# Layer norm, LoRA mixture-of-experts feed-forward, and causal rotary attention

A Trainium2 kernel in raw Bass, and a series of changes to it. Each change is traced through the code, then its result is given.

The kernel runs `ffn(0)`, then attention over `PAIRS` = 8 head pairs, then `ffn(1)`, on 2048 tokens held as four chunks of 512. Every engine has its own instruction stream, and only named semaphores with running counts order the streams. To keep precision on PE, a value is split into a high F32R copy and the remainder that `low` subtracts, and `product` adds three matmuls of these parts. In `ffn_chunk` the hidden width is walked in `HT` = 6 tiles: PE forms up and gate products for two routed branches `j`, ACT applies Silu, DVE multiplies into `hid`, and the two branches are added into the single buffer `mixed`. ACT and Pool (DVE for the 64-row last tile) turn `mixed` into `mixed_h` and `mixed_l`, which have two slots chosen by `m % 2` and are read by PE's `down`.

## The inputs

The reference program's inputs, by name, type and shape:

~~~text
L0_attn_x: float32 [2, 1024, 256]
L0_attn_wq: float32 [256, 16, 128]
L0_attn_wk: float32 [256, 16, 128]
L0_attn_wv: float32 [256, 16, 128]
L0_attn_wo: float32 [16, 128, 256]
L0_ffn_gate_w: float32 [8, 256]
L0_ffn_w_up: float32 [704, 256]
L0_ffn_w_gate: float32 [704, 256]
L0_ffn_w_down: float32 [256, 704]
L0_ffn_up_A: float32 [8, 16, 256]
L0_ffn_up_B: float32 [8, 704, 16]
L0_ffn_gate_A: float32 [8, 16, 256]
L0_ffn_gate_B: float32 [8, 704, 16]
L0_ffn_down_A: float32 [8, 16, 704]
L0_ffn_down_B: float32 [8, 256, 16]
~~~

## The kernel

This version passes the check below. Parts that the changes do not touch are left out, as marked.

~~~python
from contextlib import ExitStack
import numpy as np
import concourse.bass as bass
from concourse import mybir
ALU = mybir.AluOpType
ACT = mybir.ActivationFunctionType
AX = mybir.AxisListType
F32 = mybir.dt.float32
F32R = mybir.dt.float32r
BF16 = mybir.dt.bfloat16
U32 = mybir.dt.uint32
I32 = mybir.dt.int32
ds = bass.ds
P = 128
BATCH, SEQ, D = 2, 1024, 256
TOKENS = BATCH * SEQ
TILES = TOKENS // P
SEQ_TILES = SEQ // P
KT = D // P
CHUNK = 512
CHUNKS = TOKENS // CHUNK
CT = CHUNK // P
HEADS, HD = 16, 128
PAIRS = HEADS // 2
EXPERTS, RANK, HIDDEN = 8, 16, 704
ER = EXPERTS * RANK
FULL = HIDDEN // P
TAIL = HIDDEN - FULL * P
HT = FULL + 1
ALPHA = 2.0
EPS = 1e-5
SCALE = 1.0 / float(np.sqrt(np.float32(HD)))
MASKED = -1e30
HUGE = 3.0e38
BASE_TILES = 2 * FULL + 1
LORA_TILES = 2 * FULL + 2
OFF_A = 0
OFF_ROUTE = OFF_A + KT * 2 * ER
OFF_BASE = OFF_ROUTE + KT * EXPERTS
OFF_LORA = OFF_BASE + KT * BASE_TILES * P
OFF_DOWN_A = OFF_LORA + LORA_TILES * P
OFF_DOWN = OFF_DOWN_A + HT * ER
OFF_DOWN_B = OFF_DOWN + HT * D
FFN_COLS = OFF_DOWN_B + D
EARLY_SPLITS = 6
PIECES = 5
PIECE = FFN_COLS // PIECES
SPLITS = 2 * PIECES
SPLIT = FFN_COLS // SPLITS
assert SPLIT * SPLITS == FFN_COLS
MASK_ROWS = 4 * EXPERTS
ROUTE_CHAIN, ROUTE_MAX, ROUTE_SHIFTED, ROUTE_SUMMED = 12, 6, 7, 8
EX_M1, EX_CM1, EX_M2, EX_CM2, EX_C1, EX_C2 = range(6)
EX_COLS = 6 * P
BU, BG, L0, L1, D1, D2, OUT0, OUT1 = range(8)
SPREAD_BANKS = [BU, D1, D2, BU, D1, D2]
LN_BANKS = [(BU, BG), (L0, L1), (D1, D2), (OUT0, OUT1)]
LOGIT_BANKS = [BU, BG, D2, BU]
TURNED_BANKS = [D1, D1, D1, OUT0]
T_BANK, PV_BANK = 4, 6
MISC_BANKS = [1, 3, 7, 3, 7, 7, 7, 7]
UNITS = 4
STEPS = UNITS * SEQ_TILES
T_LAG, PV_LAG, OUT_LAG = 2, 5, 8
ROPE_LAG = 2
DRAIN_STEPS = OUT_LAG + 1
EARLY_NORMS = 3
STATS_AT, STATS_STEP = [-11, -6, 6], [1, 1, 0]
NORM_AT, TURN_AT = [-1, 2, 7], [2, 3, 8]
SPLIT_AT, DRAIN_SPLITS = 3, 5
GROUPS_AT = [0, 1, 2, 3, 4, 6, 8, 10]
UNIT_GROUPS = 12
KINDS = ["v", "k", "q", "o"]
RAW_OF = {"k": 0, "q": 1, "v": 2, "o": 2}
def tile_groups(i):
    first = 1 - i % 2
# ... lines 77 to 82 left out
def build(nc, x_in, ffn_w, expand_w, attn_w, rope_w, out):
    with ExitStack() as ctx:
        def sem(name):
            return ctx.enter_context(nc.semaphore(name))
        def sbuf(stack, name, shape, dt=F32):
            return stack.enter_context(nc.sbuf_tensor(name, shape, dt))
# ... lines 89 to 99 left out
        ps = ctx.enter_context(nc.psum_tensor("ps", [P, 8, 512], F32))
# ... lines 101 to 199 left out
        hid_done = sem("hid_done")
        hid_high = sem("hid_high")
        hid_ready = sem("hid_ready")
        mixed_done = sem("mixed_done")
        mixed_high = sem("mixed_high")
        mixed_ready = sem("mixed_ready")
        mixed_used = sem("mixed_used")
        tail_mixed = sem("tail_mixed")
        tail_ready = sem("tail_ready")
        down_a_done = sem("down_a_done")
        dm_parts = sem("dm_parts")
        dm_raw = sem("dm_raw")
        dm_high = sem("dm_high")
# ... lines 213 to 244 left out
        def need(eng, semaphore, count):
            if not isinstance(count, int) or count > 0:
                eng.wait_ge(semaphore, count)
        def low(eng, dst, src, high):
            return eng.tensor_tensor(dst, src, high.bitcast(F32), ALU.subtract)
        def logitsT(c):
            return (base_up, base_gate)[c // 2][0:EXPERTS, c % 2, :]
        def rope_low_part(eng, index, u, k):
            eng.wait_ge(proj_high, index + 1)
            h, l = ((kT_h, kT_l), (qT_h, qT_l))[k % 2]
            cols = slice(512 * (k // 2), 512 * (k // 2) + 512)
            low(eng, l[:, u % 2, cols], rot[:, k % 2], h[:, u % 2, cols]).then_inc(proj_ready, 1)
# ... lines 257 to 272 left out
        def w_lora(w, tile):
            at = OFF_LORA + tile * P
            return w[:, at:at + P]
        def w_down_a(w, m):
            at = OFF_DOWN_A + m * ER
            return w[:, at:at + ER]
        def w_down(w, m):
            at = OFF_DOWN + m * D
            return w[:, at:at + D]
# ... lines 282 to 308 left out
        def misc_bank(t):
            return MISC_BANKS[t % SEQ_TILES] if t < STEPS else MISC_BANKS[-1]
# ... lines 311 to 339 left out
        def _(sp):
            def load_ffn():
                for n in range(PIECES):
                    at = slice(n * PIECE, (n + 1) * PIECE)
                    sp.dma_start(w_in[:, at], ffn_w[:, at]).then_inc(w_loaded[n], 16)
                sp.dma_start(expand_raw[:], expand_w).then_inc(expand_loaded, 16)
            def load(p, kind):
                sp.dma_start(w_raw[RAW_OF[kind]][:], attn_w[p, KINDS.index(kind)]).then_inc(wa_loaded[kind], 16)
            def load_pair(p):
                for kind, last, count in (("k", "k", p), ("q", "q", p), ("v", "o", p), ("o", "v", p + 1)):
# ... lines 350 to 376 left out
        def _(pool):
# ... lines 378 to 383 left out
            pool.affine_select(out=causal[:, SEQ - P:], in_=causal[:, SEQ - P:], compare_op=ALU.is_ge,
                               fill=MASKED, base=0, pattern=[[-1, P]], channel_multiplier=1)\
                .then_inc(consts_made, 1)
            def layer_norm(n, k=0):
                pool.wait_ge(ln_var, n + 1)
                pool.tensor_tensor(rstd[:, k], var_eps[:, k], minus_half[:], ALU.pow).then_inc(ln_rstd, 1)
            def split_ffn(f, n):
                pool.wait_ge(w_high, SPLITS * f + n + 1)
                at = slice(n * SPLIT, (n + 1) * SPLIT)
                low(pool, w_l[:, at], w_in[:, at], w_h[:, at]).then_inc(w_ready, 1)
            def router(f):
                pool.wait_ge(route_chain, ROUTE_CHAIN * f + ROUTE_MAX)
# ... lines 396 to 400 left out
            def ffn_chunk(g, c, f, first):
# ... lines 402 to 404 left out
                for m in range(HT):
                    rows = P if m < FULL else TAIL
                    for j in range(2 if m < FULL else 1):
                        if j == 1:
                            pool.wait_ge(hid_done, 12 * g + 2 * m + 2)
                            if m == 0:
                                need(pool, tail_ready, 2 * g)
                            else:
                                pool.wait_ge(mixed_ready, 5 * g + m)
                            pool.tensor_tensor(mixed[:], hid[:, 0], hid[:, 1], ALU.add).then_inc(mixed_done, 1)
                        pool.wait_ge(hid_high, 12 * g + 2 * m + j + 1)
                        low(pool, hid_l[0:rows, m % 2, j], hid[0:rows, j], hid_h[0:rows, m % 2, j])\
                            .then_inc(hid_ready, 1)
                        if f == 0 and not first and (m, j) == (3, 0):
                            layer_norm(c + 3)
                    if m < FULL:
                        pool.wait_ge(mixed_high, 6 * g + m + 1)
                        low(pool, mixed_l[:, m % 2], mixed[:], mixed_h[:, m % 2]).then_inc(mixed_ready, 1)
            def ffn(f):
                if f == 0:
                    for c in range(CHUNKS):
                        layer_norm(c, c % 2)
                        if c == CHUNKS - 2:
                            split_ffn(f, 0)
                else:
                    layer_norm(2 * CHUNKS + EARLY_NORMS, EARLY_NORMS % 2)
                    pool.wait_ge(y_added, 8 * PAIRS)
                pool.iota(expert_i[:], pattern=[[1, EXPERTS]], base=0, channel_multiplier=0).then_inc(route_whole, 1)
                for n in range(1 if f == 0 else DRAIN_SPLITS, EARLY_SPLITS):
                    split_ffn(f, n)
                router(f)
                for n in range(EARLY_SPLITS, SPLITS):
                    split_ffn(f, n)
                ffn_chunk(4 * f, 0, f, True)
                if f == 0:
                    ffn_chunk(1, 1, f, False)
                with pool.Fori(2 - f, CHUNKS) as c:
                    ffn_chunk(c + 4 * f, c, f, False)
            def rope_sin(index, ch):
                pool.wait_ge(proj_swapped, index + 1)
                need(pool, proj_rot, index)
                pool.tensor_tensor(rot_sin[:], swapped[:], rope[:, 1, 512 * ch:512 * ch + 512], ALU.mult)\
                    .then_inc(proj_sin, 1)
            def attention(p, first, last):
                for t in range(STEPS + (DRAIN_STEPS if last else 0)):
                    q, s = tile_at(p, t - 1)
                    if s < STEPS and not (first and t == 0):
                        n = P * (s % SEQ_TILES + 1)
                        pool.wait_ge(inv_done, STEPS * q + s + 1)
                        pool.nop(nofuse=True)
                        pool.tensor_scalar(probs[s % 4][:, 0:n], probs[s % 4][:, 0:n], inv_sum[:, s % 4:s % 4 + 1], 1.0,
                                           ALU.mult, ALU.mult).then_inc(probs_ready, 1)
                    side = side_work(p, t, first, last)
                    if side and side[0] == "proj":
                        rope_sin(side[2], side[3] // 2)
                    turn = rotation_to_end(p, t, first, last)
                    if turn:
                        rope_low_part(pool, turn[2], turn[1], turn[3])
                    if last:
                        for c in range(EARLY_NORMS):
                            if t == STEPS + STATS_AT[c] + CT * STATS_STEP[c] + 1:
                                layer_norm(2 * CHUNKS + c, c % 2)
                        if 0 <= t - STEPS - SPLIT_AT - 1 < DRAIN_SPLITS:
                            split_ffn(1, t - STEPS - SPLIT_AT - 1)
            ffn(0)
            pool.wait_ge(rope_loaded, 16)
            for k in range(4):
                rope_sin(k, k // 2)
                if k == 0:
                    layer_norm(2 * CHUNKS - 1)
            for i in range(2):
                pool.memset(pT_h[i][:, 0, 0:P].bitcast(F32), 0.0)
                last_zero = pool.memset(pT_l[i][:, 0, 0:P].bitcast(F32), 0.0)
            last_zero.then_inc(zeroed, 1)
            attention(0, True, False)
# ... lines 480 to 484 left out
        def _(act):
            def split_ffn(f, n):
                act.wait_ge(w_loaded[n // 2], 16 * (f + 1))
                at = slice(n * SPLIT, (n + 1) * SPLIT)
                act.activation(w_h[:, at], w_in[:, at], ACT.Copy).then_inc(w_high, 1)
            def keep_logits(f, c):
                act.wait_ge(logitsT_done, 4 * f + c + 1)
                act.activation(logitsT(c), ps[0:EXPERTS, LOGIT_BANKS[c], :], ACT.Copy).then_inc(logitsT_kept, 1)
            def layer_norm_high(n, c, banks=(OUT0, OUT1)):
                for kt in range(KT):
                    act.wait_ge(xn_turned, KT * n + (kt + 1))
                    act.activation(xnT_h[:, kt, chunk_cols(c)], ps[:, banks[kt], :], ACT.Copy)\
                        .then_inc(xn_high, 1)
            def ffn_chunk(g, c, f, first, turns=False):
                if turns:
                    layer_norm_high(c + 2, c - 2, (D1, D2))
                act.wait_ge(mask_turned, g + 1)
                act.activation(maskT_h[:], ps[:, BU, :], ACT.Copy).then_inc(mask_high, 1)
                for e in range(EX_C2 + 1):
                    act.wait_ge(spread_done, 6 * g + e + 1)
                    act.activation(spread[:, e], ps[:, SPREAD_BANKS[e], :], ACT.Copy).then_inc(spread_kept, 1)
                    for s in ((), (), (), (0,), (1, 2), (3,))[e]:
                        act.wait_ge(um_raw, 4 * g + s + 1)
                        act.activation(um_h[:, s], (up_act, hid)[s % 2][:, s // 2], ACT.Copy).then_inc(um_high, 1)
                for m in range(HT):
                    rows = P if m < FULL else TAIL
                    act.wait_ge(base_done, 11 * g + (2 * m + 1 if m > 0 else 2))
                    if m >= 2:
                        act.wait_ge(up_summed, 12 * g + 2 * (m - 1))
                    else:
                        need(act, up_summed, 12 * g)
                    act.activation(base_up[0:rows, m % 2], ps[0:rows, BU, :], ACT.Copy).then_inc(base_up_kept, 1)
                    if m > 0:
                        act.wait_ge(mixed_done, 5 * g + m)
                        act.activation(mixed_h[:, (m - 1) % 2], mixed[:], ACT.Copy).then_inc(mixed_high, 1)
                    for j in range(2):
                        act.wait_ge(up_summed, 12 * g + 2 * m + j + 1)
                        act.activation(up_act[0:rows, j], up_act[0:rows, j], ACT.Silu).then_inc(up_act_done, 1)
                        act.wait_ge(hid_done, 12 * g + 2 * m + j + 1)
                        act.activation(hid_h[0:rows, m % 2, j], hid[0:rows, j], ACT.Copy).then_inc(hid_high, 1)
                act.wait_ge(tail_mixed, g + 1)
                act.wait_ge(mixed_used, g + 1)
                act.activation(mixed_h[0:TAIL, FULL % 2], mixed[0:TAIL], ACT.Copy).then_inc(mixed_high, 1)
                act.wait_ge(dm_raw, g + 1)
                act.activation(dm_h[:], base_gate[:, 0], ACT.Copy).then_inc(dm_high, 1)
            def ffn(f):
                if f == 0:
                    for c in range(CHUNKS):
                        layer_norm_high(c, c, LN_BANKS[c])
                        for n in range(2 * c, 2 * c + 2):
                            split_ffn(f, n)
                        if c > 0:
                            keep_logits(f, c - 1)
                else:
                    layer_norm_high(2 * CHUNKS + EARLY_NORMS - 1, EARLY_NORMS - 1, LN_BANKS[EARLY_NORMS - 1])
                    act.wait_ge(y_added, 8 * PAIRS)
                    for c in range(EARLY_NORMS):
                        keep_logits(f, c)
                    for n in range(DRAIN_SPLITS, EARLY_SPLITS):
                        split_ffn(f, n)
                    layer_norm_high(2 * CHUNKS + EARLY_NORMS, EARLY_NORMS, LN_BANKS[EARLY_NORMS])
                keep_logits(f, CHUNKS - 1)
                for n in range(2 * CHUNKS if f == 0 else EARLY_SPLITS, SPLITS):
                    split_ffn(f, n)
                act.wait_ge(expand_loaded, 16 * (f + 1))
                act.activation(expand[:].rearrange("p a b -> p (a b)"), expand_raw[:], ACT.Copy).then_inc(expand_ready, 1)
                act.wait_ge(route_chain, ROUTE_CHAIN * f + ROUTE_SHIFTED)
                act.activation(route[:], route[:], ACT.Exp).then_inc(route_exp, 1)
                act.activation(table_scratch[:], minus_half[:, 0:1], ACT.Silu)
                ffn_chunk(4 * f, 0, f, True)
                if f == 0:
                    ffn_chunk(1, 1, f, False)
                with act.Fori(2 - f, CHUNKS) as c:
                    ffn_chunk(c + 4 * f, c, f, False, f == 0)
                if f == 0:
                    layer_norm_high(2 * CHUNKS - 2, CHUNKS - 2, (D1, D2))
            def split_pair(kind, p):
                act.wait_ge(wa_loaded[kind], 16 * (p + 1))
                if kind in "kq":
                    need(act, proj_done, 16 * p - (kind == "k"))
                elif kind == "v":
                    need(act, v_done, 8 * p)
                else:
                    need(act, y_done, 8 * p)
                act.activation(wa_h[kind][:].rearrange("p a b -> p (a b)"), w_raw[RAW_OF[kind]][:], ACT.Copy)\
                    .then_inc(wa_high[kind], 1)
            def swap_halves(index, bank):
                act.wait_ge(proj_cos, index + 1)
                need(act, proj_sin, index)
                act.activation(swapped[0:64], ps[64:128, bank, :], ACT.Copy)
                act.activation(swapped[64:128], ps[0:64, bank, :], ACT.Copy).then_inc(proj_swapped, 1)
            def rope_high(index, u, k):
                act.wait_ge(proj_rot, index + 1)
                h = (kT_h, qT_h)[k % 2]
                act.activation(h[:, u % 2, 512 * (k // 2):512 * (k // 2) + 512], rot[:, k % 2], ACT.Copy)\
                    .then_inc(proj_high, 1)
            def value_high(index, b, k, bank):
                act.wait_ge(v_done, index + 1)
                act.activation(v_h[:, b, 2 * k:2 * k + 2, :].rearrange("p a b -> p (a b)"), ps[:, bank, :],
                               ACT.Copy).then_inc(v_high, 1)
            def attention(p, first, last):
                for t in range(STEPS + (DRAIN_STEPS if last else 0)):
                    tile = tile_of_step(p, t, T_LAG + 1, first)
                    if tile:
                        q, s = tile
                        i = s % SEQ_TILES
                        half = P * (i % 2)
                        for n, (slot, count) in enumerate(tile_groups(i)):
                            act.wait_ge(turned, groups_before(q, s) + n + 1)
                            bank = T_BANK + (GROUPS_AT[i] + n) % 2
                            act.activation(pT_h[i // 2 % 2][:, slot:slot + count, half:half + P],
                                           ps[:, bank, 0:P * count].rearrange("p (a b) -> p a b", a=count),
                                           ACT.Copy).then_inc(pT_high, 1)
                    turn = rotation_to_end(p, t, first, last)
                    if turn:
                        rope_high(turn[2], turn[1], turn[3])
                    chunk = chunk_of_step(p, t, PV_LAG + 1, first)
                    if chunk:
                        u, c, index, _, _ = chunk
                        dst = oA_h[:, 256 * c:256 * c + 256] if u % 2 == 0 else oB_h[:, c % 2]
                        act.wait_ge(pv_done, index + 1)
                        act.activation(dst, ps[:, PV_BANK, 0:256], ACT.Copy).then_inc(o_high, 1)
                    side = side_work(p, t, first, last)
                    if side and side[0] == "v":
                        value_high(side[2], side[1], side[3], misc_bank(t))
                    if t < STEPS:
                        view, a, n = score_view(t % 2, t % SEQ_TILES)
                        act.wait_ge(max_done, STEPS * p + t + 1)
                        if not (first and t < 4):
                            act.wait_ge(turned, groups_through(*tile_at(p, t - 4)))
                        act.activation(probs[t % 4][:, 0:a * n].rearrange("p (a n) -> p a n", a=a), view, ACT.Exp,
                                       bias=neg_max[:, t % 4:t % 4 + 1], scale=-1.0,
                                       accum_out=row_sum[:, t % 4:t % 4 + 1]).then_inc(exp_done, 1)
                    if side and side[0] == "proj":
                        swap_halves(side[2], misc_bank(t))
                    if t == 8:
                        split_pair("o", p)
                    if t == 17 and not last:
                        split_pair("v", p + 1)
                    if t == 21 and not last:
                        split_pair("k", p + 1)
                    if t == 23 and not last:
                        split_pair("q", p + 1)
                    if last:
                        for c in range(EARLY_NORMS):
                            if t == STEPS + TURN_AT[c] + 1:
                                layer_norm_high(2 * CHUNKS + c, c, LN_BANKS[c])
                        if 0 <= t - STEPS - SPLIT_AT < DRAIN_SPLITS:
                            if t == STEPS + SPLIT_AT:
                                act.wait_ge(scores_done, STEPS * PAIRS)
                            split_ffn(1, t - STEPS - SPLIT_AT)
            ffn(0)
            act.activation(table_scratch[:], minus_half[:, 0:1], ACT.Exp)
            act.wait_ge(out_done, 2 * CHUNKS)
            for kind in "kq":
                split_pair(kind, 0)
            swap_halves(0, 0)
            for k in range(4):
                if k < 3:
                    swap_halves(k + 1, k + 1)
                rope_high(k, 0, k)
                if k == 0:
                    split_pair("v", 0)
                if k == 1:
                    layer_norm_high(2 * CHUNKS - 1, CHUNKS - 1)
            attention(0, True, False)
            with act.Fori(1, PAIRS - 1) as p:
                attention(p, False, False)
            attention(PAIRS - 1, False, True)
            ffn(1)
        @block.vector
        def _(dve):
            def layer_norm_stats(n, c, k=0):
                for tt in range(CT):
                    tile_stats(c, tt, k, tt == CT - 1)
                aggregate(n, k)
            def tile_stats(c, tt, k, is_last):
                ins = dve.bn_stats(stats[:, k, tt, :], x_sb[:, ds(CT * c + tt, 1), :].rearrange("p a d -> p (a d)"))
                if is_last:
                    ins.then_inc(ln_stats, 1)
            def aggregate(n, k):
# ... lines 666 to 671 left out
                dve.tensor_scalar(var_eps[:, k], mean_var[:, k, :, 1], EPS, None, ALU.add).then_inc(ln_var, 1)
            def layer_norm(n, c, k=0, dst=xn, ahead=0, tiles=range(CT)):
                if tiles[0] == 0:
                    dve.wait_ge(ln_rstd, n + 1)
                    need(dve, xn_turned, KT * (n - ahead))
                for tt in tiles:
                    ins = dve.tensor_scalar(dst[:, tt, :], x_sb[:, ds(CT * c + tt, 1), :].rearrange("p a d -> p (a d)"),
                                            mean_var[:, k, tt, 0:1], rstd[:, k, tt:tt + 1], ALU.subtract, ALU.mult)
                if tiles[-1] == CT - 1:
                    ins.then_inc(xn_ready, 1)
            def layer_norm_low(n, c, banks=(OUT0, OUT1)):
                for kt in range(KT):
                    dve.wait_ge(xn_high, KT * n + (kt + 1))
                    low(dve, xnT_l[:, kt, chunk_cols(c)], ps[:, banks[kt], :], xnT_h[:, kt, chunk_cols(c)])\
                        .then_inc(xnT_ready, 1)
# ... lines 687 to 756 left out
            def ffn_chunk(g, c, f, first, turns=False):
# ... lines 758 to 761 left out
                dve.wait_ge(mask_high, g + 1)
                low(dve, maskT_l[:], ps[:, BU, :], maskT_h[:]).then_inc(mask_ready, 1)
                dve.wait_ge(low_rank, 2 * g + 2)
                for s in range(4):
# ... lines 766 to 780 left out
                for m in range(HT):
# ... lines 782 to 787 left out
                    for j in range(2):
# ... lines 789 to 806 left out
                        dve.wait_ge(gate_summed, 12 * g + 2 * m + j + 1)
                        dve.tensor_tensor(hid[0:rows, j], up_act[0:rows, j], hid[0:rows, j], ALU.mult).then_inc(hid_done, 1)
                        if not first and m == 1:
                            update_x(g - 1, c - 1, (j,))
                        if f == 0 and not first:
                            norm_before(g, c, m, j)
                    if m == FULL:
                        dve.wait_ge(mixed_ready, 5 * g + 5)
                        dve.wait_ge(hid_done, 12 * g + 12)
                        dve.tensor_tensor(mixed[0:rows], hid[0:rows, 0], hid[0:rows, 1], ALU.add).then_inc(tail_mixed, 1)
                        dve.wait_ge(hid_high, 12 * g + 12)
                        low(dve, hid_l[0:rows, m % 2, 1], hid[0:rows, 1], hid_h[0:rows, m % 2, 1]).then_inc(tail_ready, 1)
                        dve.wait_ge(mixed_high, 6 * g + 6)
                        low(dve, mixed_l[0:rows, m % 2], mixed[0:rows], mixed_h[0:rows, m % 2]).then_inc(tail_ready, 1)
                dve.wait_ge(down_a_done, g + 1)
                for j in range(2):
# ... lines 823 to 828 left out
            def ffn(f):
                if f == 0:
                    dve.memset(cm_pad[:], 0.0)
                    for c in range(CHUNKS + 1):
                        if c < CHUNKS:
                            dve.wait_ge(x_loaded[c], 16)
                            if c == 0:
                                dve.wait_ge(consts_made, 5)
                            layer_norm_stats(c, c, c % 2)
                        if c > 0:
                            layer_norm(c - 1, c - 1, (c - 1) % 2, xn_of(c - 1), min(c - 1, 1))
                        if c > 1:
                            layer_norm_low(c - 2, c - 2, LN_BANKS[c - 2])
                else:
                    dve.wait_ge(y_added, 8 * PAIRS)
                    dve.nop(nofuse=True)
                    last = 2 * CHUNKS + EARLY_NORMS
                    layer_norm_stats(last, EARLY_NORMS, EARLY_NORMS % 2)
                    dve.memset(cm_pad[:], 0.0)
                    layer_norm_low(last - 1, EARLY_NORMS - 1, LN_BANKS[EARLY_NORMS - 1])
                    layer_norm(last, EARLY_NORMS, EARLY_NORMS % 2, xn_of(EARLY_NORMS), 1)
                layer_norm_low(8 * f + CHUNKS - 1, CHUNKS - 1, LN_BANKS[CHUNKS - 1])
                router(f)
                ffn_chunk(4 * f, 0, f, True)
                if f == 0:
                    ffn_chunk(1, 1, f, False)
                with dve.Fori(2 - f, CHUNKS) as c:
                    ffn_chunk(c + 4 * f, c, f, False, f == 0)
                if f == 0:
                    layer_norm_low(2 * CHUNKS - 2, CHUNKS - 2, (D1, D2))
                update_x(4 * f + 3, CHUNKS - 1)
            def split_pair(kind, p):
                dve.wait_ge(wa_high[kind], p + 1)
                low(dve, wa_l[kind][:].rearrange("p a b -> p (a b)"), w_raw[RAW_OF[kind]][:],
                    wa_h[kind][:].rearrange("p a b -> p (a b)")).then_inc(wa_ready[kind], 1)
            def rope_cos(index, k, bank):
                dve.wait_ge(proj_done, index + 1)
                need(dve, proj_ready, index - 1)
                dve.tensor_tensor(rot[:, k % 2], ps[:, bank, :], rope[:, 0, 512 * (k // 2):512 * (k // 2) + 512],
                                  ALU.mult).then_inc(proj_cos, 1)
            def rope_sum(index, k):
                dve.wait_ge(proj_cos, index + 1)
                dve.wait_ge(proj_sin, index + 1)
                dve.tensor_tensor(rot[:, k % 2], rot[:, k % 2], rot_sin[:], ALU.add).then_inc(proj_rot, 1)
# ... lines 873 to 901 left out
            def attention(p, first, last):
                for t in range(STEPS + (DRAIN_STEPS if last else 0)):
# ... lines 904 to 917 left out
                        dve.wait_ge(scores_done, STEPS * p + t + 1)
                        dve.nop(nofuse=True)
                        dve.tensor_tensor_reduce(out=view, in0=view,
                                                 in1=causal[:, SEQ - a * n:].rearrange("p (a n) -> p a n", a=a),
                                                 scale=-SCALE, scalar=HUGE, op0=ALU.add, op1=ALU.min,
                                                 accum_out=neg_max[:, t % 4:t % 4 + 1]).then_inc(max_done, 1)
                    tile = tile_of_step(p, t, T_LAG + 1, first)
                    if tile:
                        q, s = tile
                        i = s % SEQ_TILES
                        half = P * (i % 2)
                        for n, (slot, count) in enumerate(tile_groups(i)):
                            dve.wait_ge(pT_high, groups_before(q, s) + n + 1)
# ... lines 931 to 942 left out
                        h, l = ((oA_h[:, 256 * c:256 * c + 256], oA_l[:, 256 * c:256 * c + 256]) if u % 2 == 0
                                else (oB_h[:, c % 2], oB_l[:, c % 2]))
                        dve.wait_ge(o_high, index + 1)
                        low(dve, l, ps[:, PV_BANK, 0:256], h).then_inc(o_ready, 1)
                    if t % 2 == 0:
                        invert_sum(p, t, first)
                    if t == 8:
                        split_pair("o", p)
                    if t == 17 and not last:
                        split_pair("v", p + 1)
                    if t == 21 and not last:
                        split_pair("k", p + 1)
                    if t == 23 and not last:
                        split_pair("q", p + 1)
                    if last:
                        for c in range(EARLY_NORMS):
                            norm_early(2 * CHUNKS + c, c, t - STEPS)
            ffn(0)
            for kind in "kq":
                split_pair(kind, 0)
            dve.wait_ge(rope_loaded, 16)
            rope_cos(0, 0, 0)
            dve.wait_ge(x_updated, 2 * CHUNKS)
            layer_norm_stats(2 * CHUNKS - 1, CHUNKS - 1)
            rope_cos(1, 1, 1)
            rope_sum(0, 0)
            layer_norm(2 * CHUNKS - 1, CHUNKS - 1, dst=xn_last)
            rope_low_part(dve, 0, 0, 0)
            rope_cos(2, 2, 2)
            rope_sum(1, 1)
            split_pair("v", 0)
            rope_low_part(dve, 1, 0, 1)
            rope_cos(3, 3, 3)
            rope_sum(2, 2)
            layer_norm_low(2 * CHUNKS - 1, CHUNKS - 1)
            rope_low_part(dve, 2, 0, 2)
            rope_sum(3, 3)
            rope_low_part(dve, 3, 0, 3)
            attention(0, True, False)
            with dve.Fori(1, PAIRS - 1) as p:
                attention(p, False, False)
            attention(PAIRS - 1, False, True)
            ffn(1)
        @block.tensor
        def _(pe):
            def product(dst, w, x, start, stop, skip=False):
                pe.matmul(dst, w[0], x[0], start=start, stop=False, skip_group_check=skip)
                pe.matmul(dst, w[0], x[1], start=False, stop=False, skip_group_check=skip)
                return pe.matmul(dst, w[1], x[0], start=False, stop=stop, skip_group_check=skip)
            def xnT(kt, cols):
                return xnT_h[:, kt, cols], xnT_l[:, kt, cols]
            def layer_norm(n, src=xn, banks=(OUT0, OUT1)):
                pe.wait_ge(xn_ready, n + 1)
                for kt in range(KT):
                    if banks == (OUT0, OUT1):
                        need(pe, xnT_ready, KT * n - (KT - 1) + kt)
                    for tt in range(CT):
                        ins = pe.transpose(ps[:, banks[kt], P * tt:P * tt + P], src[:, tt, P * kt:P * kt + P], ident[:])
                    ins.then_inc(xn_turned, 1)
# ... lines 1002 to 1038 left out
            def ffn_chunk(g, c, f, first, turns=False):
# ... lines 1040 to 1058 left out
                if not first:
                    base(BG, FULL)
                pe.wait_ge(mask_ready, g + 1)
                for e in range(EX_C2 + 1):
                    bank = SPREAD_BANKS[e]
                    if turns and e == 1:
                        pe.wait_ge(xnT_ready, KT * (c + 3))
                    if e >= 3:
                        pe.wait_ge(spread_kept, 6 * g + e - 2)
                    pe.matmul(ps[:, bank, :], expand[:, e], maskT_h[:], start=True, stop=False)
                    pe.matmul(ps[:, bank, :], expand[:, e], maskT_l[:], start=False, stop=True).then_inc(spread_done, 1)
                def lora(bank, tile, s, start=True, stop=True):
                    return product(ps[:, bank, :], (w_lora(w_h, tile), w_lora(w_l, tile)), (um_h[:, s], um_l[:, s]), start, stop)
                def down_a(m, j):
                    if m == FULL and j == 1:
                        pe.wait_ge(tail_ready, 2 * g + 1)
                    else:
                        pe.wait_ge(hid_ready, 11 * g + 2 * m + j + 1)
                    if m == 0 and j == 0:
                        pe.wait_ge(spread_kept, 6 * g + 6)
                    return product(ps[:, D1 + j, :], (w_down_a(w_h, m), w_down_a(w_l, m)),
                                   (hid_h[:, m % 2, j], hid_l[:, m % 2, j]), m == 0, m == HT - 1)
                def down(m):
                    if m < FULL:
                        pe.wait_ge(mixed_ready, 5 * g + m + 1)
                    else:
                        pe.wait_ge(tail_ready, 2 * g + 2)
                    if m == 0:
                        if first:
                            pe.wait_ge(xnT_ready, (2 * f + 1) * KT * CHUNKS)
                        else:
                            pe.wait_ge(x_updated, 2 * g)
                    for tt in range(CT):
                        tok = slice(P * tt, P * tt + P)
                        ins = product(ps[:, OUT0 + tt // 2, D * (tt % 2):D * (tt % 2) + D],
                                      (mixed_h[:, m % 2, tok], mixed_l[:, m % 2, tok]),
                                      (w_down(w_h, m), w_down(w_l, m)), m == 0 and tt % 2 == 0, False, skip=True)
                    return ins
                for m in range(HT):
                    if m == 0:
                        pe.wait_ge(spread_kept, 6 * g + 4)
                    else:
                        pe.wait_ge(base_up_kept, 6 * g + m)
                    if m < FULL:
# ... lines 1103 to 1110 left out
                        for j in range(2):
# ... lines 1112 to 1122 left out
                            if m > 0 or j > 0:
                                pe.wait_ge(gate_summed, 12 * g + 2 * m + j)
                            lora(L1, FULL + m, 2 * j + 1).then_inc(lora_done, 1)
                            if m > 0:
                                down_a(m - 1, j)
                    else:
                        base(BU, 2 * FULL)
                        for j in range(2):
                            pe.wait_ge((up_summed, gate_summed)[j], 12 * g + 2 * m)
                            lora(L0 + j, 2 * FULL, 2 * j, True, False)
                            lora(L0 + j, 2 * FULL + 1, 2 * j + 1, False, True).then_inc(lora_done, 1)
                            down_a(m - 1, j)
                down(HT - 3).then_inc(mixed_used, 1)
                down(HT - 2)
                down_a(HT - 1, 0)
                down_a(HT - 1, 1).then_inc(down_a_done, 1)
                down(HT - 1)
            def ffn(f):
                if f == 0:
                    pe.wait_ge(consts_made, 5)
                if f == 0:
                    for c in range(CHUNKS):
                        layer_norm(c, xn_of(c), LN_BANKS[c])
                        if c > 0:
                            router_logits(f, c - 1)
                else:
                    for c in range(EARLY_NORMS):
                        router_logits(f, c)
                    pe.wait_ge(y_added, 8 * PAIRS)
                    layer_norm(2 * CHUNKS + EARLY_NORMS, xn_of(EARLY_NORMS), LN_BANKS[EARLY_NORMS])
                turn_logits(f, range(CHUNKS - 1))
                router_logits(f, CHUNKS - 1)
                low_rank_products(4 * f, 0, (0,))
                turn_logits(f, range(CHUNKS - 1, CHUNKS))
                low_rank_products(4 * f, 0, (1,))
                pe.wait_ge(w_ready, SPLITS * f + EARLY_SPLITS)
                pe.wait_ge(expand_ready, f + 1)
                ffn_chunk(4 * f, 0, f, True)
                if f == 0:
                    ffn_chunk(1, 1, f, False)
                with pe.Fori(2 - f, CHUNKS) as c:
                    ffn_chunk(c + 4 * f, c, f, False, f == 0)
                if f == 0:
                    turn_before(2 * CHUNKS - 2, CHUNKS)
                down_b(4 * f + 3)
            bank_user = {}
            def bank_free(bank):
                if bank in bank_user:
                    kind, index = bank_user[bank]
                    pe.wait_ge({"proj": proj_swapped, "v": v_ready, "o": y_added}[kind], index + 1)
                elif bank == MISC_BANKS[-1]:
                    pe.wait_ge(xnT_ready, KT * 2 * CHUNKS)
# ... lines 1175 to 1209 left out
            def scores(p, t, first):
                u, i = unit_of(t)
                view, a, n = score_view(t % 2, i)
                if not (first and t < 2):
                    pe.wait_ge(exp_done, STEPS * p + t - 1)
                elif t == 1:
                    pe.wait_ge(proj_swapped, 4)
                if i in (4, 5):
                    bank_free(2 * (t % 2) + 1)
                if i % 4 == 0:
                    pe.wait_ge(proj_ready, 4 * (UNITS * p + u) + 2 + i // 2)
                for part_at in range(a):
                    cols = max(n, 256)
# ... lines 1223 to 1269 left out
            def attention(p, first, last):
                if not first:
                    bank_user.update({1: ("proj", 16 * p), 3: ("v", 8 * p + 1), 7: ("v", 8 * p + 3)})
                for t in range(STEPS + (DRAIN_STEPS if last else 0)):
                    if t < STEPS:
                        scores(p, t, first)
                    side(p, t, first, last)
                    chunk = chunk_of_step(p, t, PV_LAG, first)
                    if chunk:
                        weigh(*chunk, first and chunk[0] == 0)
                    y = out_of_step(p, t, OUT_LAG, first)
                    if y:
                        project_out(*y, misc_bank(t))
                    tile = tile_of_step(p, t, T_LAG, first)
                    if tile:
                        turn(*tile)
                    for c in range(EARLY_NORMS if last else 0):
                        if t == STEPS + TURN_AT[c]:
                            if c == 0:
                                pe.wait_ge(exp_done, STEPS * PAIRS)
                            if c == 2:
                                pe.wait_ge(pT_ready, UNITS * UNIT_GROUPS * PAIRS)
                            layer_norm(2 * CHUNKS + c, xn_of(c), LN_BANKS[c])
            ffn(0)
            for k in range(4):
                if k < 2:
                    pe.wait_ge(wa_ready["kq"[k]], 1)
                project(k, 0, k, k)
            layer_norm(2 * CHUNKS - 1, xn_last)
            attention(0, True, False)
            with pe.Fori(1, PAIRS - 1) as p:
                attention(p, False, False)
            attention(PAIRS - 1, False, True)
            ffn(1)
def pack_ffn(gate_w, w_up, w_gate, w_down, up_A, up_B, gate_A, gate_B, down_A, down_B):
    def by_kt(a):
        return a.reshape(KT, P, -1).transpose(1, 0, 2)
# ... lines 1307 to 1347 left out
def kernel(**inputs):
# ... lines 1349 to 1361 left out
    args = [nc.dram_tensor(n, a.shape, mybir.dt.from_np(a.dtype), kind="ExternalInput").ap() for n, a in arrays.items()]
    out = nc.dram_tensor("out", (TOKENS, D), F32, kind="ExternalOutput").ap()
# ... lines 1364 to 1367 left out
~~~

## The check

Each version is built for the chip and then run in the instruction-level simulator with its race detector on. The run must end, and the outputs must be finite and agree with the reference within bounds. A version can fail by a data race (a PSUM bank conflict among them), a semaphore race, a deadlock, NaN or inf, wrong values, a read of memory that it has not written, or a refusal by the build. The simulator fills memory that was never written with NaN and refuses most reads of bytes that still belong to an earlier tile.

## Change 1, to the kernel above

~~~diff
--- before.py
+++ after.py
@@ -409,8 +409,6 @@
                             pool.wait_ge(hid_done, 12 * g + 2 * m + 2)
                             if m == 0:
                                 need(pool, tail_ready, 2 * g)
-                            else:
-                                pool.wait_ge(mixed_ready, 5 * g + m)
                             pool.tensor_tensor(mixed[:], hid[:, 0], hid[:, 1], ALU.add).then_inc(mixed_done, 1)
                         pool.wait_ge(hid_high, 12 * g + 2 * m + j + 1)
                         low(pool, hid_l[0:rows, m % 2, j], hid[0:rows, j], hid_h[0:rows, m % 2, j])\
~~~

The change removes the Pool wait on `mixed_ready` that preceded the add into `mixed` for every `m` above 0. Two things are to be checked: whether the ACT copy of `mixed` into `mixed_h` has finished before Pool's next add overwrites `mixed`, and whether Pool's own `low` into `mixed_l` has finished reading `mixed` before that same add.

With `FULL` = 5, ACT copies `mixed` once for each `m` from 0 to 4 and once for the last tile, so `mixed_high` rises by six per chunk. Pool's iteration `m` waits `mixed_high` at `6 * g + m + 1`, the count of the copy of that same sum, before its own subtraction. Pool therefore reaches the next add only after ACT has read `mixed`.

The subtraction `low(pool, mixed_l[:, m % 2], mixed[:], mixed_h[:, m % 2])` also reads `mixed`, and its completion is reported on `mixed_ready`. Before the next add Pool now waits for `hid_high` at `12 * g + 2 * m + 3`, which counts ACT copies of `hid`, and `hid_done` at `12 * g + 2 * m + 4`, which counts DVE multiplies into `hid`. Neither count is raised by the subtraction. From `m` = 1 on, the add overwrites `mixed` with that read unproven.

The Trainium skill's page "GPSIMD Engine Reference" has each core finish its share of the same 16 partitions before its next instruction, so a chip's data would survive; the race detector still rejects the write.

Verdict: it fails with a data race.

Result: the version failed with a data race.

~~~text
RaceCondition: Single-core race (core 0)
WRITE(mixed) without proper synchronization with prior op READ(mixed) which is Pool instruction #34, but this WRITE is only synchronized with Pool instructions through #33.
Prior Instruction I-196 :  PL TensorTensor wait:S[mixed_high]>=1 out=[dt.float32r@mixed_l_set:[[1024, 128], [1, 512]]] in=[dt.float32@mixed_set:[[512, 128], [1, 512]], dt.float32@mixed_h_set:[[1024, 128], [1, 512]]] op=AluOpType.subtract  update:S[mixed_ready]++1
Current Instruction I-200 :  PL TensorTensor wait:S[hid_done]>=4 out=[dt.float32@mixed_set:[[512, 128], [1, 512]]] in=[dt.float32@hid_set:[[1024, 128], [1, 512]], dt.float32@hid_set+512:[[1024, 128], [1, 512]]] op=AluOpType.add  update:S[mixed_done]++1
~~~

## Change 2, to the kernel above

~~~diff
--- before.py
+++ after.py
@@ -203,7 +203,6 @@
         mixed_done = sem("mixed_done")
         mixed_high = sem("mixed_high")
         mixed_ready = sem("mixed_ready")
-        mixed_used = sem("mixed_used")
         tail_mixed = sem("tail_mixed")
         tail_ready = sem("tail_ready")
         down_a_done = sem("down_a_done")
@@ -523,7 +522,6 @@
                         act.wait_ge(hid_done, 12 * g + 2 * m + j + 1)
                         act.activation(hid_h[0:rows, m % 2, j], hid[0:rows, j], ACT.Copy).then_inc(hid_high, 1)
                 act.wait_ge(tail_mixed, g + 1)
-                act.wait_ge(mixed_used, g + 1)
                 act.activation(mixed_h[0:TAIL, FULL % 2], mixed[0:TAIL], ACT.Copy).then_inc(mixed_high, 1)
                 act.wait_ge(dm_raw, g + 1)
                 act.activation(dm_h[:], base_gate[:, 0], ACT.Copy).then_inc(dm_high, 1)
@@ -1090,10 +1088,9 @@
                             pe.wait_ge(x_updated, 2 * g)
                     for tt in range(CT):
                         tok = slice(P * tt, P * tt + P)
-                        ins = product(ps[:, OUT0 + tt // 2, D * (tt % 2):D * (tt % 2) + D],
-                                      (mixed_h[:, m % 2, tok], mixed_l[:, m % 2, tok]),
-                                      (w_down(w_h, m), w_down(w_l, m)), m == 0 and tt % 2 == 0, False, skip=True)
-                    return ins
+                        product(ps[:, OUT0 + tt // 2, D * (tt % 2):D * (tt % 2) + D],
+                                (mixed_h[:, m % 2, tok], mixed_l[:, m % 2, tok]),
+                                (w_down(w_h, m), w_down(w_l, m)), m == 0 and tt % 2 == 0, False, skip=True)
                 for m in range(HT):
                     if m == 0:
                         pe.wait_ge(spread_kept, 6 * g + 4)
@@ -1127,12 +1124,12 @@
                                 down_a(m - 1, j)
                     else:
                         base(BU, 2 * FULL)
+                        down(m - 2)
                         for j in range(2):
                             pe.wait_ge((up_summed, gate_summed)[j], 12 * g + 2 * m)
                             lora(L0 + j, 2 * FULL, 2 * j, True, False)
                             lora(L0 + j, 2 * FULL + 1, 2 * j + 1, False, True).then_inc(lora_done, 1)
                             down_a(m - 1, j)
-                down(HT - 3).then_inc(mixed_used, 1)
                 down(HT - 2)
                 down_a(HT - 1, 0)
                 down_a(HT - 1, 1).then_inc(down_a_done, 1)
~~~

The change drops the semaphore `mixed_used` and issues `down(m - 2)` for the last tile before its `lora` products instead of after the loop. Two things are to be checked: whether `down(HT - 3)` has read its slot of `mixed_h` and `mixed_l` before the tail is written there, and whether its wait on `mixed_ready` can be met without the `lora` products that follow.

Slot `FULL % 2` = 1 of `mixed_h` and `mixed_l` holds `m` = 3 and then the last tile, `m` = 5. `down(HT - 3)` is `down(3)`, and as `down(m - 2)` it now precedes, on PE, the `lora(L0 + j, ...)` pairs that raise `lora_done`. ACT writes the slot after `tail_mixed`, which DVE raises after `hid_done` at `12 * g + 12`, and that `hid` is built from those `lora` products. The Trainium skill's page "TensorE: Matmul & The Clock Gate" says matmuls complete in program order, so `down(3)` has read the slot by then. DVE writes `mixed_l` later still, after `mixed_high` at `6 * g + 6`.

`down(3)` waits `mixed_ready` at `5 * g + 4`, Pool's subtraction for `m` = 3. That needs `mixed_high` at `6 * g + 4`, which ACT raises in iteration 4 after `base_done` at `11 * g + 9`, `up_summed` at `12 * g + 6` and `mixed_done` at `5 * g + 4`; the add behind it needs `hid_done` at `12 * g + 8`. All these counts belong to tiles 0 to 4, so none needs the last tile's `lora`. Pool's `layer_norm(c + 3)` at `(3, 0)` also comes before that add, but the kernel already holds tile 4's Silu behind `mixed_done` at `5 * g + 4`, so what it waits for cannot come from the last tile.

Verdict: it passes the check.

Result: the version passed the check.

## Change 3, on top of change 2

~~~diff
--- before.py
+++ after.py
@@ -408,8 +408,6 @@
                             pool.wait_ge(hid_done, 12 * g + 2 * m + 2)
                             if m == 0:
                                 need(pool, tail_ready, 2 * g)
-                            else:
-                                pool.wait_ge(mixed_ready, 5 * g + m)
                             pool.tensor_tensor(mixed[:], hid[:, 0], hid[:, 1], ALU.add).then_inc(mixed_done, 1)
                         pool.wait_ge(hid_high, 12 * g + 2 * m + j + 1)
                         low(pool, hid_l[0:rows, m % 2, j], hid[0:rows, j], hid_h[0:rows, m % 2, j])\
@@ -521,8 +519,11 @@
                         act.activation(up_act[0:rows, j], up_act[0:rows, j], ACT.Silu).then_inc(up_act_done, 1)
                         act.wait_ge(hid_done, 12 * g + 2 * m + j + 1)
                         act.activation(hid_h[0:rows, m % 2, j], hid[0:rows, j], ACT.Copy).then_inc(hid_high, 1)
-                act.wait_ge(tail_mixed, g + 1)
-                act.activation(mixed_h[0:TAIL, FULL % 2], mixed[0:TAIL], ACT.Copy).then_inc(mixed_high, 1)
+                    if m < FULL:
+                        act.wait_ge(mixed_done, 5 * g + m + 1)
+                    else:
+                        act.wait_ge(tail_mixed, g + 1)
+                    act.activation(mixed_h[0:rows, m % 2], mixed[0:rows], ACT.Copy).then_inc(mixed_high, 1)
                 act.wait_ge(dm_raw, g + 1)
                 act.activation(dm_h[:], base_gate[:, 0], ACT.Copy).then_inc(dm_high, 1)
             def ffn(f):
~~~

The change removes Pool's `mixed_ready` wait before the add into `mixed` and puts an ACT copy of `mixed` into `mixed_h` at the end of each `m` iteration, in place of the tail copy. Two things are to be checked: whether every ACT read of `mixed` ends before Pool's next add, and whether `mixed_high` rises by the six per chunk that its waits count.

The block under `if m > 0:` that writes `mixed_h[:, (m - 1) % 2]` stays, so ACT reads each sum from 0 to 4 twice: at the end of iteration `m`, and in iteration `m + 1` before that iteration's Silu. Pool's next add waits for `hid` values made from that Silu, and ACT's queue is strict FIFO, so both ACT reads end first. Pool's own subtraction lost its `mixed_ready` wait, which is a second fault.

`mixed_high` rises by 6 + 5 = 11 per chunk against waits that count six. The surplus is itself the break: the end of `m` = 0 writes slot 0 of `mixed_h`, and iteration 1 writes slot `(1 - 1) % 2` = 0 again. Between them ACT waits on `base_done` and `up_summed`, which no printed wait ties to the first copy, and on `mixed_done` at `5 * g + 1`, already met; that add rests on ACT's Silu work for `m` = 0, issued before the first copy. So the two writes of `mixed_h` are unordered.

This comes before Pool's fault, whose add needs a Silu queued behind it. The rewrite repeats equal bytes; the miscount could let a reader of `mixed_h` pass its wait before its copy is made.

Verdict: it fails with a data race.

Result: the version failed with a data race.

~~~text
RaceCondition: Single-core race (core 0)
WRITE(mixed_h) without proper synchronization with prior op WRITE(mixed_h) which is Activation instruction #42, but this WRITE is only synchronized with Activation instructions through #40.
Prior Instruction I-1304 : ACT Activation wait:S[mixed_done]>=1 out=[dt.float32r@mixed_h_set:[[1024, 128], [1, 512]]] in=[dt.float32@mixed_set:[[512, 128], [1, 512]], 0, 1, 0] func=ActivationFunctionType.Copy  update:S[mixed_high]++1
Current Instruction I-1308 : ACT Activation wait:S[mixed_done]>=1 out=[dt.float32r@mixed_h_set:[[1024, 128], [1, 512]]] in=[dt.float32@mixed_set:[[512, 128], [1, 512]], 0, 1, 0] func=ActivationFunctionType.Copy  update:S[mixed_high]++1
~~~

## Change 4, on top of change 2

~~~diff
--- before.py
+++ after.py
@@ -513,16 +513,16 @@
                     else:
                         need(act, up_summed, 12 * g)
                     act.activation(base_up[0:rows, m % 2], ps[0:rows, BU, :], ACT.Copy).then_inc(base_up_kept, 1)
-                    if m > 0:
-                        act.wait_ge(mixed_done, 5 * g + m)
-                        act.activation(mixed_h[:, (m - 1) % 2], mixed[:], ACT.Copy).then_inc(mixed_high, 1)
                     for j in range(2):
                         act.wait_ge(up_summed, 12 * g + 2 * m + j + 1)
                         act.activation(up_act[0:rows, j], up_act[0:rows, j], ACT.Silu).then_inc(up_act_done, 1)
                         act.wait_ge(hid_done, 12 * g + 2 * m + j + 1)
                         act.activation(hid_h[0:rows, m % 2, j], hid[0:rows, j], ACT.Copy).then_inc(hid_high, 1)
-                act.wait_ge(tail_mixed, g + 1)
-                act.activation(mixed_h[0:TAIL, FULL % 2], mixed[0:TAIL], ACT.Copy).then_inc(mixed_high, 1)
+                    if m < FULL:
+                        act.wait_ge(mixed_done, 5 * g + m + 1)
+                    else:
+                        act.wait_ge(tail_mixed, g + 1)
+                    act.activation(mixed_h[0:rows, m % 2], mixed[0:rows], ACT.Copy).then_inc(mixed_high, 1)
                 act.wait_ge(dm_raw, g + 1)
                 act.activation(dm_h[:], base_gate[:, 0], ACT.Copy).then_inc(dm_high, 1)
             def ffn(f):
~~~

The change moves ACT's copy of `mixed` into `mixed_h` from the next iteration to the end of iteration `m`, the tail included. Two things are to be checked: whether `down(m - 2)` has finished reading `mixed_h[:, m % 2]` before the copy writes it, and whether `mixed_done` for `m` can arrive before ACT copies the next `base_up`.

ACT's copy for `m` writes slot `m % 2`, which `down(m - 2)` reads. It follows ACT's waits on `hid_done` at `12 * g + 2 * m + 2` and on `mixed_done` at `5 * g + m + 1`, or for the last tile `tail_mixed` at `g + 1`. That `hid` rests on the iteration's last `lora` on PE, behind which that iteration queues only `down_a`; `down(m - 2)` stands ahead, for tiles 2 to 4 in lines left out and for the last tile right after `base(BU, 2 * FULL)`. For `m` = 0 and 1 the slot's last reader is the previous chunk's `down(4)` or `down(5)`, further ahead still. Matmuls complete in program order, so the slot has been read.

`mixed_done` comes from Pool's add. It needs `hid_done`, for which ACT has already waited, and `mixed_ready` at `5 * g + m`, which rests on the copy for `m - 1`, made one iteration earlier. Pool's `layer_norm(c + 3)` at `(3, 0)` waits on DVE's `ln_var`. A `norm_before` call from `m` = 4 on cannot be its source: it follows `hid` of tile 4, whose Silu the version it starts from already held behind `mixed_done` at `5 * g + 4`.

None of this takes the next `base_up`, and six copies per chunk still match the waits up to `6 * g + 6`.

Verdict: it passes the check.

Result: the version passed the check.
